# A change to a kernel

A Trainium2 kernel in raw Bass. Each change is traced through the code before it is run; then its result is given, and at the end why.

## The inputs

The reference program's inputs, by name, type and shape:

~~~text
x: float32 [4, 512, 256]
ctx_1024: float32 [4, 512, 256]
g_xattn: float32 [1]
g_ffn: float32 [1]
L0_xattn_Wq: float32 [256, 256]
L0_xattn_bq: float32 [256]
L0_xattn_Wk: float32 [256, 256]
L0_xattn_bk: float32 [256]
L0_xattn_Wv: float32 [256, 256]
L0_xattn_bv: float32 [256]
L0_xattn_Wf: float32 [16, 64]
L0_xattn_bf: float32 [64]
L0_xattn_Wo: float32 [256, 256]
L0_xattn_bo: float32 [256]
L0_ffn_index_b: int32 [512]
L0_ffn_index_t: int32 [512]
L0_ffn_sw1: float32 [128, 256]
L0_ffn_sb1: float32 [128]
L0_ffn_sw2: float32 [128, 256]
L0_ffn_sb2: float32 [128]
L0_ffn_sw3: float32 [256, 128]
L0_ffn_sb3: float32 [256]
L0_ffn_s_ln_g: float32 [128]
L0_ffn_s_ln_b: float32 [128]
L0_ffn_sg_w: float32 [1, 256]
L0_ffn_sg_b: float32 [1]
L0_ffn_eg_w: float32 [8, 256]
L0_ffn_eg_b: float32 [8]
L0_ffn_exp_bias: float32 [8]
L0_ffn_ew1: float32 [8, 128, 256]
L0_ffn_eb1: float32 [8, 128]
L0_ffn_ew2: float32 [8, 128, 256]
L0_ffn_eb2: float32 [8, 128]
L0_ffn_ew3: float32 [8, 256, 128]
L0_ffn_eb3: float32 [8, 256]
L0_ffn_sel_ln_g: float32 [128]
L0_ffn_sel_ln_b: float32 [128]
~~~

## The kernel

This version passes the check below. Parts that the changes do not touch are left out, as marked.

~~~python
from contextlib import ExitStack
import concourse.bass as bass
from concourse import mybir
P = 128
F32 = mybir.dt.float32
F32R = mybir.dt.float32r
BF16 = mybir.dt.bfloat16
I32 = mybir.dt.int32
U32 = mybir.dt.uint32
ALU = mybir.AluOpType
ACT = mybir.ActivationFunctionType
AX_X = mybir.AxisListType.X
LN_EPS = 1e-5
ATT_EPS = 1e-8
def flamingo_block(nc, x, ctx_t, w_q, w_k, w_v, w_o, w_f_diag, rows_a, rows_b, cols, sw12, sw3, w_gate, ew, eb, index,
                   ident, part_mask, out):
    NB, S, D = 4, 512, x.shape[1]
    N = NB * S
    T = S // P
    KD = D // P
    HD, FD = 16, w_f_diag.shape[1] // 8
    PAIRS = D // (2 * HD)
    PG = PAIRS // KD
    H = sw3.shape[0]
    E = w_gate.shape[1] - 1
    EP = E // 2
    MT = index.shape[2]
    M = MT * P
    EC = ew.shape[1]
    ECB = EC // NB
    assert 2 * FD == P and H == P and PG == 4 and T == 4 and MT == 4 and KD == 2 and ECB * NB == EC
    R_BV, R_BF, R_BO, R_GX = 0, D, D + FD, 2 * D + FD
    R_SB, R_GB, R_XB = 0, 2 * H + D, 2 * H + D + E + 1
    C_BQ, C_BK, C_BF, C_SG, C_SB, C_EG, C_EB = 0, 2, 4, 5, 6, 7, 8
    scratch_x1 = nc.dram_tensor("scratch_x1", (N, D), F32).ap()
    scratch_sh = nc.dram_tensor("scratch_sh", (N, D), F32).ap()
    def by_tile(a):
        return a.rearrange("(g p) d -> p g d", p=P)
    def by_k(a):
        return a.rearrange("(k p) n -> p k n", p=P)
    with ExitStack() as ctx:
        def sb(name, shape, dt=F32):
            return ctx.enter_context(nc.sbuf_tensor(name, shape, dt))
        def sb_split(name, shape):
            return sb(name + "_hi", shape, F32R), sb(name + "_lo", shape, F32R)
        def sem(name):
            return ctx.enter_context(nc.semaphore(name))
        wq2, wk2, wv2, wo2 = (sb_split(n, [P, KD, D]) for n in ("wq", "wk", "wv", "wo"))
        wf2 = sb_split("wf", [P, 8 * FD])
        sw12_2 = sb_split("sw12s", [P, KD, 2 * H])
# ... lines 51 to 69 left out
        xs = sb("xs", [P, NB * T, D])
        x1 = xs
        ctx_sb = sb("ctx_sb", [P, KD, S])
        ctx2 = sb_split("ctx", [P, KD, S])
        kT2 = sb_split("kT", [P, KD, S])
        vv = sb("vv", [P, T, D])
        x_cur = sb("x_cur", [P, T, D])
# ... lines 77 to 79 left out
        xnT2 = sb_split("xnT", [P, KD, S])
# ... lines 81 to 105 left out
        nm3 = sb("nm3", [P, T])
        rs3 = sb("rs3", [P, T])
        xg, shg = (qf[:, 2 * n:2 * n + 2, :].rearrange("p a n -> p (a n)").rearrange("p (t d) -> p t d", t=MT)
                   for n in range(2))
        ebs = qf[:, 4:8, :]
        xgn, base, fin = xs[:, 0:4, :], xs[:, 4:8, :], xs[:, 8:12, :]
        acc_h, acc_y = xs[:, 12:16, :], ctx_sb[:].rearrange("p k (n d) -> p (k n) d", d=D)
        part_h = (x_cur[:], at[:].rearrange("p k (n d) -> p (k n) d", d=D))
        part_y = (xn[:], ew_st[:, 0:2, :].rearrange("p k (n d) -> p (k n) d", d=D))
        xgT2 = kT2
        sgm, hum, hzm, znm = (vv[:, n, :].rearrange("p (i h) -> p i h", i=2) for n in range(4))
        zfm = kf_sum[:, S:S + 2 * P].rearrange("p (i q) -> p i q", i=2)
        zTm2 = tuple(a[:, 1, :].rearrange("p (i q) -> p i q", q=P) for a in aT2)
        idx_i = sb("idx_i", [P, 2, MT], I32)
        idf = sb("idf", [P, 8, MT])
        gidx = sb("gidx", [P, MT], U32)
        sidx = sb("sidx", [P, MT], U32)
        stg = sb("stg", [P, MT, 6])
        mvg = sb("mvg", [P, MT, 2])
# ... lines 125 to 146 left out
        bank = [ctx.enter_context(nc.psum_tensor(f"bank{i}", [P, 512], F32)) for i in range(8)]
        down_bank = [bank[n] for n in (5, 6, 7, 5, 6, 7, 5, 6, 0, 1, 2, 3, 5, 6, 7, 0)]
        down_before = [max((v for v in range(u) if down_bank[v] is down_bank[u]), default=None) for u in range(16)]
        def halves(b):
            return b[:].rearrange("p (t d) -> p t d", t=2)
        def quarters(b):
            return b[:].rearrange("p (t d) -> p t d", t=4)
# ... lines 154 to 161 left out
        x_cur_in, cur_ready, held, pool_held, act_held = (
            sem(n) for n in ("x_cur_in", "cur_ready", "held", "pool_held", "act_held"))
        (w_hi, w_lo, ctx0_hi, ctx_hi, ctx_ready, ew_hi, ew_lo, kT_hi, kT_ready, xnT_hi, xnT_ready, qT_hi, qT_ready,
         aT_hi, aT_ready) = (
            sem(n) for n in ("w_hi", "w_lo", "ctx0_hi", "ctx_hi", "ctx_ready", "ew_hi", "ew_lo", "kT_hi", "kT_ready",
                             "xnT_hi", "xnT_ready", "qT_hi", "qT_ready", "aT_hi", "aT_ready"))
        pe_k, pe_v, pe_xt, pe_q, pe_kf, pe_qf, pe_kv, pe_kvt, pe_den, pe_num, pe_wo = (
            sem(n) for n in ("pe_k", "pe_v", "pe_xt", "pe_q", "pe_kf", "pe_qf", "pe_kv", "pe_kvt", "pe_den", "pe_num", "pe_wo"))
        (xn_ready, xb_ready, v_ready, kf_added, kf_ready, kfs_part, kfs_ready, qf_ready, kvs_ready, kvd_zero, kvd_ready,
         den_ready, rden_ready, at_ready, x1_ready) = (
            sem(n) for n in ("xn_ready", "xb_ready", "v_ready", "kf_added", "kf_ready", "kfs_part", "kfs_ready",
                             "qf_ready", "kvs_ready", "kvd_zero", "kvd_ready", "den_ready", "rden_ready", "at_ready",
                             "x1_ready"))
        st2_ready, mv2_ready = (sem(n) for n in ("st2_ready", "mv2_ready"))
        pe_h, pe_zt, pe_y = (sem(n) for n in ("pe_h", "pe_zt", "pe_y"))
        (sg_ready, hu_ready, hz_ready, st3_ready, mv3_ready, ve3_ready, rs3_ready,
         zn_ready, z_hi, zT_ready, sh_ready, yo_ready) = (
            sem(n) for n in ("sg_ready", "hu_ready", "hz_ready", "st3_ready",
                             "mv3_ready", "ve3_ready", "rs3_ready", "zn_ready", "z_hi", "zT_ready", "sh_ready",
                             "yo_ready"))
        idx_step, idx_ready, dve_g, rsg_ready, xgn_ready, pe_xgt, xgT_hi, xgT_ready, pe_gate, gate_added, sc_ready = (
            sem(n) for n in ("idx_step", "idx_ready", "dve_g", "rsg_ready", "xgn_ready", "pe_xgt", "xgT_hi", "xgT_ready",
                             "pe_gate", "gate_added", "sc_ready"))
        rank_ready, route_step, dif_ready, swt_ready, oh_ready, oh3_ready, pe_oht, ohT_ready, pe_eb, ebs_ready = (
            sem(n) for n in ("rank_ready", "route_step", "dif_ready", "swt_ready", "oh_ready", "oh3_ready", "pe_oht",
                             "ohT_ready", "pe_eb", "ebs_ready"))
        cw_ready, base_step = sem("cw_ready"), sem("base_step")
        (h_pick, h_two, h_half, y_pick, y_two, y_half, f_step) = (
            sem(n) for n in ("h_pick", "h_two", "h_half", "y_pick", "y_two", "y_half", "f_step"))
        h_sum, y_sum = sem("h_sum"), sem("y_sum")
        (pe_hm, h_part, hs_ready, sgm_ready, dve_m, ve_m_ready, rsm_ready, znm_ready, pe_ztm, zm_hi, zTm_ready,
# ... lines 193 to 196 left out
        def row(a, n):
            return rows_sb[:, a:a + n]
        def row2(a, n):
            return rows2_sb[:, a:a + n]
        def col(a):
            return cols_sb[:, a:a + 1]
        def bc(a, n):
            return a.unsqueeze(1).to_broadcast([P, n, a.shape[1]])
        def bcl(a, n):
            return a.unsqueeze(2).to_broadcast([P, a.shape[1], n])
        def staged(n, like):
            a = stage[:, n, :]
            return a.rearrange("p (k n) -> p k n", k=like.shape[1]) if len(like.shape) == 3 else a[:, 0:like.shape[1]]
        SPLITS = [(staged(n, w[0]), w, s_, v) for n, (w, s_, v) in enumerate(
# ... lines 211 to 214 left out
        def _(sp):
# ... lines 216 to 218 left out
            for k in range(KD):
                sp.dma_start(ctx_sb[:, k, :], ctx_v[:, k, 0:S]).then_inc((in_ctx_a, in_ctx_b)[k], 16)
            sp.dma_start(xs[:, 0:T, :], xv[:, 0:T, :]).then_inc(in_x0, 16)
            for n in range(1, 4):
                src = (w_v, w_q, w_f_diag)[n - 1]
                sp.dma_start(SPLITS[n][0], src if n == 3 else by_k(src)).then_inc(SPLITS[n][2], 16)
            sp.dma_start(rows_sb[:], rows_a.partition_broadcast(P)).then_inc(in_rows, 16)
            sp.dma_start(rows2_sb[:], rows_b.partition_broadcast(P)).then_inc(in_moe, 16)
# ... lines 227 to 229 left out
            for n in range(3):
                sp.dma_start(eb_st[n * E:n * E + E, :], eb).then_inc(in_moe, 16)
            sp.dma_start(xs[:, T:NB * T, :], xv[:, T:NB * T, :]).then_inc(in_x, 16)
            sp.dma_start(ew_st[:], ew[:, 0:ECB, :]).then_inc(in_ew, 16)
            sp.dma_start(wg_sb[:], by_k(w_gate)).then_inc(in_wg, 16)
            s1, s2, o = by_tile(scratch_x1), by_tile(scratch_sh), by_tile(out)
            def load_cur(b):
                sp.dma_start(x_cur[:], xs[:, bass.ds(b * T, T), :]).then_inc(x_cur_in, 16)
            def load_batch(b):
                sp.wait_ge(ctx_ready, b + 1)
                sp.dma_start(ctx_sb[:], ctx_v[:, :, bass.ds(b * S, S)]).then_inc(in_ctx, 16)
                sp.wait_ge(ew_lo, ECB * b)
                sp.dma_start(ew_st[:], ew[:, bass.ds(b * ECB, ECB), :]).then_inc(in_ew, 16)
            def store_x1(b):
                sp.wait_ge(x1_ready, 2 * b + 2)
                sp.dma_start(s1[:, bass.ds(b * T, T), :], x1[:, bass.ds(b * T, T), :]).then_inc(x1_stored, 16)
            sp.wait_ge(in_x, 16)
            load_cur(1)
            with sp.Fori(1, NB - 1) as b:
                load_batch(b)
                sp.wait_ge(xn_ready, 4 * b + 4)
                load_cur(b + 1)
            load_batch(NB - 1)
            store_x1(0)
            with sp.Fori(0, NB - 1) as b:
                sp.wait_ge(xn_ready, 4 * b + 4 * NB)
                load_cur(b)
                store_x1(b + 1)
            sp.wait_ge(xn_ready, 8 * NB - 4)
            load_cur(NB - 1)
            with sp.Fori(0, NB) as b:
                sp.wait_ge(sh_ready, 2 * b + 4)
                sp.dma_start(s2[:, bass.ds(b * T, T), :], sh).then_inc(sh_stored, 16)
                sp.wait_ge(yo_ready, 2 * b + 4)
                sp.dma_start(o[:, bass.ds(b * T, T), :], yo).then_inc(out_stored, 16)
            sp.wait_ge(scattered, 16 * MT)
        @block.tensor
        def _(pe):
            def mm3(dst, lhs, rhs, start, stop):
                pe.matmul(dst, lhs[0], rhs[0], start=start, stop=False)
                pe.matmul(dst, lhs[1], rhs[0], start=False, stop=False)
                return pe.matmul(dst, lhs[0], rhs[1], start=False, stop=stop)
            def cut(pair, *at):
                return tuple(a[at] for a in pair)
            ALL = slice(None)
            def tok(t):
                return slice(t * P, (t + 1) * P)
            def transposes(src, dst, k, done):
                for t in range(T):
                    last = pe.transpose(dst[:, t * P:(t + 1) * P], src[:, t, k * P:(k + 1) * P], ident_sb[:])
                last.then_inc(done, 1)
            def rows_t(n, waits, into=(bank[0], bank[1])):
                pe.wait_ge(xn_ready, 4 * n + 4)
                for k in range(KD):
                    if waits:
                        pe.wait_ge(xnT_hi, 2 * n - 1 + k)
                    transposes(xn, into[k], k, pe_xt)
            def out_proj(b, dsts):
                pe.wait_ge(aT_ready, 2 * b + 2)
                for n, dst in enumerate(dsts):
                    for t in (2 * n, 2 * n + 1):
                        for k in range(KD):
                            last = mm3(halves(dst)[:, t % 2, :], cut(aT2, ALL, k, tok(t)), cut(wo2, ALL, k),
                                       k == 0, k == KD - 1)
                    last.then_inc(pe_wo, 1)
            def key_features(b, j):
                t, c = j // 2, j % 2
                mm3(bank[2 + j % 4][:], cut(kT2, ALL, c, tok(t)), cut(wf2, ALL), True, True).then_inc(pe_kf, 1)
            def query_features(b, p):
                if p < 4:
                    pe.wait_ge(kf_added, 8 * b + p + 5)
                else:
                    pe.wait_ge(qf_ready, 8 * b + p - 3)
                mm3(bank[2 + p % 4][:], cut(wf2, ALL, slice((p % PG) * P, (p % PG + 1) * P)), cut(qT2, ALL, p // PG),
                    True, True).then_inc(pe_qf, 1)
            def attention(b, first):
                if first:
# ... lines 307 to 318 left out
                for n in range(2):
                    if not first:
                        pe.wait_ge(xnT_hi, 2 * b + 1 + n)
                    for t in (2 * n, 2 * n + 1):
                        for k in range(KD):
# ... lines 324 to 333 left out
                if first:
                    pe.wait_ge(w_lo, W_Q)
                pe.wait_ge(xnT_ready, 2 * b + 2)
                for m in range(KD):
                    pe.wait_ge(kT_hi, 2 * b + 1 + m)
# ... lines 339 to 385 left out
                for n in (1, 0):
                    for c in range(KD):
                        if n:
                            pe.wait_ge(qf_ready, 8 * b + 6 + 2 * c)
                        for g in range(PG):
                            last = pe.matmul(bank[2 + 2 * c + n][32 * g:32 * g + 32, :], kvd[:, KD * n + c, g, :],
                                             qf[:, PG * c + g, :], start=True, stop=True)
                        last.then_inc(pe_den if n else pe_num, 1)
            attention(0, True)
            pe.wait_ge(w_lo, W_O)
            with pe.Fori(1, NB) as b:
                attention(b, False)
            def bias(dst, at_):
                pe.matmul(dst, ones3[:], bias3[:, at_:at_ + 256], start=True, stop=False)
            def ffn_up(b, n):
                for t in (2 * n, 2 * n + 1):
                    dst = halves(bank[6 + n])[:, t % 2, :]
                    bias(dst, R_SB)
                    for k in range(KD):
                        last = mm3(dst, cut(xnT2, ALL, k, tok(t)), cut(sw12_2, ALL, k), False, k == KD - 1)
                last.then_inc(pe_h, 1)
            def up_again(b):
                pe.wait_ge(xnT_ready, 2 * NB + 2 * b + 2)
                for n in range(2):
                    pe.wait_ge(hz_ready, 2 * b - 1 + n)
                    ffn_up(b, n)
            def z_t(b):
                pe.wait_ge(zn_ready, 4 * b + 4)
                for t in range(T):
                    last = pe.transpose(bank[4][:, t * P:(t + 1) * P], zn[:, t, :], ident_sb[:])
                last.then_inc(pe_zt, 1)
            def ffn_down(b):
                pe.wait_ge(zT_ready, b + 1)
                pe.wait_ge(x1_ready, 2 * NB)
                for n in range(2):
                    pe.wait_ge(sh_ready, 2 * b + 1 + n)
                    pe.wait_ge(yo_ready, 2 * b + 1 + n)
                    for t in (2 * n, 2 * n + 1):
                        dst = halves(bank[2 + n])[:, t % 2, :]
                        bias(dst, R_SB + 2 * H)
                        last = mm3(dst, cut(zT2, ALL, tok(t)), cut(sw3_2, ALL), False, True)
                    last.then_inc(pe_y, 1)
            pe.wait_ge(w_lo, W_SW3)
            pe.wait_ge(bf_consts, 3)
            pe.wait_ge(parts, 5)
            pe.wait_ge(xnT_ready, 2 * NB + 2)
            ffn_up(0, 0)
            ffn_up(0, 1)
            rows_t(NB + 1, True)
            out_proj(NB - 1, (bank[2], bank[3]))
            up_again(1)
            with pe.Fori(1, NB - 1) as b:
                rows_t(b + (NB + 1), True)
                z_t(b - 1)
                up_again(b + 1)
                ffn_down(b - 1)
            z_t(NB - 2)
            ffn_down(NB - 2)
            pe.wait_ge(xgn_ready, 1)
            for k in range(KD):
                transposes(xgn, bank[k], k, pe_xgt)
            z_t(NB - 1)
            pe.wait_ge(xgT_hi, KD)
            pe.wait_ge(in_wg, 16)
            pe.wait_ge(hz_ready, 2 * NB)
            for t in range(MT):
                for k in range(KD):
# ... lines 453 to 455 left out
            def expert_up(t, j):
                if t and j < 2:
                    pe.wait_ge(h_pick, 4 * (t - 1) + 2 * j + 2)
                elif t:
                    pe.wait_ge(h_part, 4 * (t - 1) + 2 * j - 2)
                for k in range(KD):
                    last = mm3(bank[j][:], cut(xgT2, ALL, k, tok(t)), cut(ew2, ALL, k * EP + j), k == 0, k == KD - 1)
                last.then_inc(pe_hm, 1)
            def expert_bias(t):
                if t:
                    pe.wait_ge(ebs_ready, t)
                pe.matmul(bank[7][:], ohT[:, t, :], eb3p[:], start=True, stop=True).then_inc(pe_eb, 1)
            def z_expert_t(t):
                pe.wait_ge(znm_ready, t + 1)
                if t:
                    pe.wait_ge(zm_hi, t)
                else:
                    pe.wait_ge(z_hi, NB)
                pe.transpose(bank[4][:, 0:P], znm[:, t % 2, :], ident_sb[:]).then_inc(pe_ztm, 1)
# ... lines 475 to 521 left out
        def _(act):
            act.sem_inc(sh_ready, 2)
            act.sem_inc(sh_stored, 16)
            def weight_hi(n):
                st, w, s_, v = SPLITS[n]
                act.wait_ge(s_, v)
                act.activation(w[0][:], st, ACT.Copy).then_inc(w_hi, 1)
            def split_evac(dst, m, src, hi_sem, b=None):
                kw = {} if b is None else {"bias": b}
                f = ACT.Copy if b is None else ACT.Identity
                act.activation(dst[0][:, m, :], src[:], f, **kw)
                act.activation(full[:, m, :], src[:], f, **kw).then_inc(hi_sem, 1)
            weight_hi(0)
            for k in range(KD):
                act.wait_ge((in_ctx_a, in_ctx_b)[k], 16)
                act.activation(ctx2[0][:, k, :], ctx_sb[:, k, :], ACT.Copy).then_inc(ctx0_hi, 1)
            for n in range(1, 4):
                weight_hi(n)
            def rows_evac(n, low_taken, total, src=(bank[0], bank[1])):
                for k in range(KD):
                    act.wait_ge(pe_xt, 2 * n + 1 + k)
                    act.wait_ge(low_taken, total + k)
                    split_evac(xnT2, k, src[k], xnT_hi)
            def keys_evac(b, first):
                for m in range(KD):
                    act.wait_ge(pe_k, 2 * b + 1 + m)
                    if not first:
                        act.wait_ge(xnT_ready, 2 * b + 1 + m)
                    split_evac(kT2, m, bank[6 + m], kT_hi, col(C_BK + m))
            def output_hi(b, v_total):
                act.wait_ge(pe_v, v_total)
                act.sem_inc(act_held, 1)
                for c in range(KD):
                    act.wait_ge(at_ready, 2 * b + 1 + c)
                    act.activation(aT2[0][:, c, :], at[:, c, :], ACT.Copy).then_inc(aT_hi, 1)
            def expert_hi(b):
                act.wait_ge(in_ew, 16 * b + 16)
                act.sem_inc(act_held, 1)
                for n in range(ECB):
                    act.activation(ew2[0][:, b * ECB + n, :], ew_st[:, n, :], ACT.Copy).then_inc(ew_hi, 1)
            def attention(b, first):
                if first:
                    act.wait_ge(in_rows, 16)
# ... lines 565 to 575 left out
                for m in range(KD):
                    act.wait_ge(pe_q, 2 * b + 1 + m)
                    if first:
                        act.wait_ge(xnT_ready, 1 + m)
                    else:
                        act.wait_ge(kT_ready, 2 * b + 1 + m)
# ... lines 582 to 586 left out
                for p in range(PAIRS):
                    if p == 2:
                        expert_hi(b)
                    if p == 6:
                        act.wait_ge(pe_kv, b + 1)
                        act.activation(kvs[:], quarters(bank[6]), ACT.Copy).then_inc(kvs_ready, 1)
                    act.wait_ge(pe_qf, 8 * b + p + 1)
                    if first and p == 0:
                        act.wait_ge(w_lo, W_SW3)
                    act.activation(qf[:, p, :], bank[2 + p % 4][:], ACT.Relu, bias=col(C_BF)).then_inc(qf_ready, 1)
                rows_evac(b + 1, qT_ready, 2 * b + 1)
                for c in range(KD):
                    act.wait_ge(pe_den, 2 * b + c + 1)
                    if first and c == 0:
                        act.wait_ge(bf_consts, 1)
                    act.activation(at[:, c, :], bank[3 + 2 * c][:], ACT.Identity, bias=att_eps[:]).then_inc(den_ready, 1)
            attention(0, True)
            with act.Fori(1, NB) as b:
                attention(b, False)
            def rows_hi(n):
                for k in range(KD):
                    act.wait_ge(pe_xt, 2 * n + 1 + k)
                    act.activation(xnT2[0][:, k, :], bank[k][:], ACT.Copy).then_inc(xnT_hi, 1)
            def gate_sigmoid(b, n, first=False):
                act.wait_ge(pe_h, 2 * b + 1 + n)
                if not first:
                    act.wait_ge(hz_ready, 2 * b)
                act.activation(sg[:, 2 * n:2 * n + 2, :], halves(bank[6 + n])[:, :, 0:H], ACT.Sigmoid).then_inc(sg_ready, 1)
            def z_evac(b):
                act.wait_ge(pe_zt, b + 1)
                act.activation(z_full, bank[4][:], ACT.Identity, bias=col(C_SB), scale=col(C_SG))
                act.activation(zT2[0], bank[4][:], ACT.Identity, bias=col(C_SB), scale=col(C_SG)).then_inc(z_hi, 1)
            def shared_evac(b):
                for n in range(2):
                    act.wait_ge(pe_y, 2 * b + 1 + n)
                    act.wait_ge(sh_stored, 16 * b + 16)
                    act.activation(sh[:, 2 * n:2 * n + 2, :], halves(bank[2 + n]), ACT.Copy).then_inc(sh_ready, 1)
            output_hi(NB - 1, 2 * NB)
            gate_sigmoid(0, 0, True)
            gate_sigmoid(0, 1, True)
            rows_evac(NB + 1, xnT_ready, 2 * NB + 1)
            gate_sigmoid(1, 0)
            gate_sigmoid(1, 1)
            with act.Fori(1, NB - 1) as b:
                rows_hi(b + (NB + 1))
                z_evac(b - 1)
                gate_sigmoid(b + 1, 0)
                gate_sigmoid(b + 1, 1)
                shared_evac(b - 1)
            z_evac(NB - 2)
            for k in range(KD):
                act.wait_ge(pe_xgt, k + 1)
                act.activation(full[:, k, :], bank[k][:], ACT.Copy)
                act.activation(xgT2[0][:, k, :], bank[k][:], ACT.Copy).then_inc(xgT_hi, 1)
            shared_evac(NB - 2)
            z_evac(NB - 1)
            act.wait_ge(gate_added, 1)
            act.activation(sc[:], lg[:], ACT.Sigmoid).then_inc(sc_ready, 1)
            act.wait_ge(pe_oht, 1)
            act.activation(ohT[:], bank[7][:].bitcast(BF16)[0:3 * E, 0:MT * P].rearrange("p (t q) -> p t q", t=MT),
                           ACT.Copy).then_inc(ohT_ready, 1)
            act.wait_ge(dif_ready, 1)
            act.activation(swt[:, 0, :], dif[:], ACT.Sigmoid).then_inc(swt_ready, 1)
            act.activation(swt[:, 1, :], dif[:], ACT.Sigmoid, scale=-1.0).then_inc(swt_ready, 1)
            shared_evac(NB - 1)
            def pick(t, banks, made, dst, free, done):
                if t >= 2:
                    act.wait_ge(free, t - 1)
                for j in range(2):
                    act.wait_ge(made, EP * t + j + 1)
                    for par in range(2):
                        act.activation(dst[t % 2][:, 2 * j + par, :], halves(banks(j))[:, par, :], ACT.Copy,
                                       scale=oh[:, t, 2 * j + par:2 * j + par + 1]).then_inc(done, 1)
            def pick_hidden(t):
                pick(t, lambda j: bank[j], pe_hm, part_h, hs_ready, h_pick)
            def pick_down(t):
                pick(t, lambda j: down_bank[EP * t + j], pe_ym, part_y, fin_ready, y_pick)
            def expert_bias(t):
                act.wait_ge(pe_eb, t + 1)
                act.activation(ebs[:, t, :], bank[7][:], ACT.Copy).then_inc(ebs_ready, 1)
            def expert_gate(t):
                act.wait_ge(hs_ready, t + 1)
                act.activation(sgm[:, t % 2, :], acc_h[:, 2 * (t % 2), 0:H], ACT.Sigmoid).then_inc(sgm_ready, 1)
            def expert_z(t):
                act.wait_ge(pe_ztm, t + 1)
                if t >= 2:
                    act.wait_ge(zTm_ready, t - 1)
                    act.wait_ge(pe_ym, EP * (t - 1))
                act.activation(zfm[:, t % 2, :], bank[4][:, 0:P], ACT.Identity, bias=col(C_EB), scale=col(C_EG))
                act.activation(zTm2[0][:, t % 2, :], bank[4][:, 0:P], ACT.Identity, bias=col(C_EB), scale=col(C_EG))\
                   .then_inc(zm_hi, 1)
# ... lines 678 to 693 left out
        def _(dve):
            def low(dst, whole, hi, done):
                return dve.tensor_tensor(dst, whole, hi.bitcast(F32), ALU.subtract).then_inc(done, 1)
            def stats(src, st, mv, n, st_sem, mv_sem, total, by_register):
                for t in range(n):
                    last = dve.bn_stats(st[:, t, :], src(t))
                last.then_inc(st_sem, 1)
                aggregate(st, mv, n, st_sem, mv_sem, total, total, by_register)
            def aggregate(st, mv, n, st_sem, mv_sem, st_total, mv_total, by_register):
                dve.wait_ge(st_sem, st_total)
                if by_register:
                    dve.sem_inc(held, 1)
                for t in range(n):
                    last = dve.bn_aggr(mv[:, t, :], st[:, t, :])
                last.then_inc(mv_sem, 1)
                dve.wait_ge(mv_sem, mv_total)
            def weight_lo(n):
                st, w, s_, v = SPLITS[n]
                dve.wait_ge(w_hi, n + 1)
                low(w[1][:], st, w[0][:], w_lo)
            def x_stats(b):
                stats(lambda t: xs[:, T * b + t, :], st1[:, T * b:T * b + T, :], mv1[:, T * b:T * b + T, :], T,
                      st1_ready, mv1_ready, b + 1, False)
                dve.tensor_scalar(ve[:, T * b:T * b + T], mv1[:, T * b:T * b + T, 1], LN_EPS, None, ALU.add)\
                   .then_inc(ve_ready, 1)
                dve.tensor_scalar(nm[:, T * b:T * b + T], mv1[:, T * b:T * b + T, 0], -1.0, None, ALU.mult)\
                   .then_inc(ve_ready, 1)
            def bf16_parts(whole, dst, m1, m2, count):
                for n, m in enumerate((m1, m2)):
                    dve.tensor_copy(dst, whole).then_inc(parts, 1)
                    dve.wait_ge(parts, count + 2 * n + 1)
                    dve.scalar_tensor_tensor(whole, dst, m, whole, ALU.mult, ALU.add).then_inc(parts, 1)
                    dve.wait_ge(parts, count + 2 * n + 2)
                dve.tensor_copy(dst, whole).then_inc(parts, 1)
            dve.sem_inc(yo_ready, 2)
            dve.sem_inc(out_stored, 16)
# ... lines 730 to 734 left out
            def link(sem_, ins):
                step[0] += 1
                ins.then_inc(sem_, 1)
                dve.wait_ge(sem_, step[0])
# ... lines 739 to 755 left out
            dve.wait_ge(tanh_ready, 1)
            dve.tensor_scalar(tbo[:], row(R_BO, D), tanh_g[:, 0:1], None, ALU.mult).then_inc(tbo_ready, 1)
            dve.wait_ge(in_rows, 16)
            dve.wait_ge(kvd_zero, 1)
            def output_lo(b):
                for c in range(KD):
                    dve.wait_ge(aT_hi, 2 * b + c + 1)
                    low(aT2[1][:, c, :], at[:, c, :], aT2[0][:, c, :], aT_ready)
            def residual(b, srcs):
                for n, src in enumerate(srcs):
                    dve.wait_ge(xb_ready, b + 1)
                    dve.wait_ge(pe_wo, 2 * b + 1 + n)
                    rows = bass.ds(b * T + 2 * n, 2)
                    dve.scalar_tensor_tensor(x1[:, rows, :], halves(src), tanh_g[:, 0:1], xs[:, rows, :], ALU.mult, ALU.add)\
                       .then_inc(x1_ready, 1)
            def x1_stats(b):
                dve.wait_ge(x1_ready, 2 * b + 2)
                dve.sem_inc(held, 1)
                stats(lambda t: x1[:, b * T + t, :], st2, mv2, T, st2_ready, mv2_ready, b + 1, True)
                rows = bass.ds(b * T + NB * T, T)
                dve.tensor_scalar(ve[:, rows], mv2[:, :, 1], LN_EPS, None, ALU.add).then_inc(ve_ready, 1)
                dve.tensor_scalar(nm[:, rows], mv2[:, :, 0], -1.0, None, ALU.mult).then_inc(ve_ready, 1)
                dve.wait_ge(ve_ready, 2 * b + 2 * NB + 2)
            def index_rows():
# ... lines 780 to 796 left out
            def attention(b, first):
# ... lines 798 to 822 left out
                for a in range(2):
                    dve.tensor_copy(dst[64 * a:64 * a + 64, :, HD * a:HD * a + HD],
                                    src[64 * a:64 * a + 64, :, HD * a:HD * a + HD]).then_inc(kvd_ready, 1)
                if first:
                    index_rows()
                for c in range(KD):
                    dve.wait_ge(den_ready, 2 * b + c + 1)
                    dve.reciprocal(at[:, c, :], at[:, c, :]).then_inc(rden_ready, 1)
                    dve.wait_ge(rden_ready, 2 * b + c + 1)
                    dve.wait_ge(pe_num, 2 * b + c + 1)
                    dve.tensor_tensor(at[:, c, :], bank[2 + 2 * c][:], at[:, c, :], ALU.mult).then_inc(at_ready, 1)
            attention(0, True)
            with dve.Fori(1, NB) as b:
                attention(b, False)
            output_lo(NB - 1)
            def swiglu(b):
                for n in range(2):
                    dve.wait_ge(sg_ready, 2 * b + 1 + n)
                    two = slice(2 * n, 2 * n + 2)
                    dve.tensor_tensor(hu[:, two, :], halves(bank[6 + n])[:, :, 0:H], sg[:, two, :], ALU.mult)\
                       .then_inc(hu_ready, 1)
                for n in range(2):
                    two = slice(2 * n, 2 * n + 2)
                    dve.wait_ge(hu_ready, 2 * b + 1 + n)
                    dve.tensor_tensor(hz[:, two, :], halves(bank[6 + n])[:, :, H:2 * H], hu[:, two, :], ALU.mult)\
                       .then_inc(hz_ready, 1)
            def swiglu_stats(b):
                dve.wait_ge(hz_ready, 2 * b + 2)
                dve.sem_inc(held, 1)
                stats(lambda t: hz[:, t, :], st3, mv3, T, st3_ready, mv3_ready, b + 1, True)
                dve.tensor_scalar(ve3[:], mv3[:, :, 1], LN_EPS, None, ALU.add).then_inc(ve3_ready, 1)
                dve.tensor_scalar(nm3[:], mv3[:, :, 0], -1.0, None, ALU.mult).then_inc(ve3_ready, 1)
            def swiglu_norm(b, first):
                dve.wait_ge(rs3_ready, b + 1)
                dve.wait_ge(ve3_ready, 2 * b + 2)
                if not first:
                    dve.wait_ge(pe_zt, b)
                for t in range(T):
                    dve.tensor_scalar(zn[:, t, :], hz[:, t, :], nm3[:, t:t + 1], rs3[:, t:t + 1], ALU.add, ALU.mult)\
                       .then_inc(zn_ready, 1)
            def rows_lo(n):
                for k in range(KD):
                    dve.wait_ge(xnT_hi, 2 * n + 1 + k)
                    low(xnT2[1][:, k, :], bank[k][:], xnT2[0][:, k, :], xnT_ready)
            def shared_out(b):
                for n in range(2):
                    dve.wait_ge(sh_ready, 2 * b + 3 + n)
                    dve.wait_ge(out_stored, 16 * b + 16)
                    dve.scalar_tensor_tensor(yo[:, 2 * n:2 * n + 2, :], halves(bank[2 + n]), tanh_g[:, 1:2],
                                             x1[:, bass.ds(b * T + 2 * n, 2), :], ALU.mult, ALU.add).then_inc(yo_ready, 1)
            swiglu(0)
            swiglu_stats(0)
            residual(NB - 1, (bank[2], bank[3]))
            swiglu_norm(0, True)
            x1_stats(NB - 1)
            swiglu(1)
            with dve.Fori(1, NB - 1) as b:
                rows_lo(b + (NB + 1))
                swiglu_stats(b)
                swiglu_norm(b, False)
                swiglu(b + 1)
                shared_out(b - 1)
            step[0] = 0
            dve.wait_ge(xg_in, 16 * MT)
            for t in range(MT):
                last = dve.bn_stats(stg[:, t, :], xg[:, t, :])
            link(dve_g, last)
            for t in range(MT):
                last = dve.bn_aggr(mvg[:, t, :], stg[:, t, :])
            link(dve_g, last)
            link(dve_g, dve.tensor_scalar(veg[:], mvg[:, :, 1], LN_EPS, None, ALU.add))
            link(dve_g, dve.tensor_scalar(nmg[:], mvg[:, :, 0], -1.0, None, ALU.mult))
            swiglu_stats(NB - 1)
            dve.wait_ge(rsg_ready, 1)
            for t in range(MT):
# ... lines 898 to 924 left out
            dve.wait_ge(swt_ready, 2)
            dve.tensor_scalar(cw[:], swt[:], tanh_g[:, 1:2], None, ALU.mult).then_inc(cw_ready, 1)
            def select(t, banks, made, start, acc, done, rest, rest_half, total_sem):
                for j in (2, 3):
# ... lines 929 to 947 left out
            def expert_hidden(t):
# ... lines 949 to 957 left out
                link(dve_m, dve.bn_aggr(mvm[:, t, :], stm[:, t, :]))
                dve.tensor_scalar(vem[:, t:t + 1], mvm[:, t, 1:2], LN_EPS, None, ALU.add).then_inc(ve_m_ready, 1)
                link(dve_m, dve.tensor_scalar(nmm[:, t:t + 1], mvm[:, t, 0:1], -1.0, None, ALU.mult))
            def expert_norm(t):
                i = t % 2
                dve.wait_ge(rsm_ready, t + 1)
                if t >= 2:
                    dve.wait_ge(pe_ztm, t - 1)
                dve.tensor_scalar(znm[:, i, :], hzm[:, i, :], nmm[:, t:t + 1], rsm[:, t:t + 1], ALU.add, ALU.mult)\
                   .then_inc(znm_ready, 1)
            def combine(t):
                select(t, lambda j: down_bank[EP * t + j], pe_ym, ebs[:, t, 2 * H:2 * H + D], acc_y, y_part,
                       part_y, y_half, y_sum).then_inc(f_step, 1)
                dve.wait_ge(f_step, t + 1)
                dve.wait_ge(base_ready, t + 1)
                dve.scalar_tensor_tensor(fin[:, t, :], acc_y[:, 2 * (t % 2), :], cw[:, 0, t:t + 1], base[:, t, :],
                                         ALU.mult, ALU.add).then_inc(fin_ready, 1)
# ... lines 975 to 983 left out
        def _(pool):
# ... lines 985 to 987 left out
            pool.dma_start(pm_sb[:], part_mask).then_inc(in_pm, 16)
            def norm_prepare(n):
                pool.wait_ge(ve_ready, 2 * n + 2)
                pool.sem_inc(pool_held, 1)
                rows = bass.ds(n * T, T)
                pool.tensor_tensor(rs_cur[:], ve[:, rows], neg_half[:, 0:T], ALU.pow).then_inc(cur_ready, 1)
                pool.tensor_tensor(nm_cur[:], nm[:, rows], ones_sb[:, 0:T], ALU.mult).then_inc(cur_ready, 1)
            def norm_rows(n, src):
                pool.wait_ge(cur_ready, 2 * n + 2)
                if src is x_cur:
                    pool.wait_ge(x_cur_in, 16 * n)
                    pool.wait_ge(pe_xt, 2 * n)
                pool.sem_inc(pool_held, 1)
                for t in range(T):
                    pool.tensor_scalar(xn[:, t, :], src[:, t, :], nm_cur[:, t:t + 1], rs_cur[:, t:t + 1],
                                       ALU.add, ALU.mult).then_inc(xn_ready, 1)
                pool.wait_ge(xn_ready, 4 * n + 4)
                pool.sem_inc(pool_held, 1)
            def low(pair, m, b, hi_sem, done):
                pool.wait_ge(hi_sem, 2 * b + 1 + m)
                pool.tensor_tensor(pair[1][:, m, :], full[:, m, :], pair[0][:, m, :].bitcast(F32), ALU.subtract)\
                    .then_inc(done, 1)
            def attention(b, first):
# ... lines 1011 to 1023 left out
                for pair, hi_sem, done in (*(order if first else order[::-1]), (qT2, qT_hi, qT_ready)):
                    if first and pair is qT2:
                        pool.wait_ge(tbo_ready, 1)
                        pool.tensor_tensor(xs[:, rows, :], xs[:, rows, :], bc(tbo[:], T), ALU.add).then_inc(xb_ready, 1)
                    for m in range(KD):
                        low(pair, m, b, hi_sem, done)
                if not first:
                    pool.tensor_tensor(xs[:, rows, :], xs[:, rows, :], bc(tbo[:], T), ALU.add).then_inc(xb_ready, 1)
                    norm_prepare(b + 1)
                pool.wait_ge(kf_ready, 8 * b + 4)
                pool.tensor_tensor(kf_sum[:], kf[:, 0, :], kf[:, 1, :], ALU.add).then_inc(kfs_part, 1)
                for t in (2, 3):
                    pool.wait_ge(kfs_part, 2 * b + t - 1)
                    pool.wait_ge(kf_ready, 8 * b + 2 * t + 2)
                    pool.tensor_tensor(kf_sum[:], kf_sum[:], kf[:, t, :], ALU.add)\
                        .then_inc(kfs_part if t == 2 else kfs_ready, 1)
                if first:
                    norm_prepare(1)
                norm_rows(b + 1, x_cur)
            attention(0, True)
            with pool.Fori(1, NB) as b:
                attention(b, False)
            def rs3_pow(b):
                pool.wait_ge(ve3_ready, 2 * b + 2)
                pool.tensor_tensor(rs3[:], ve3[:], neg_half[:, 0:T], ALU.pow).then_inc(rs3_ready, 1)
            def z_low(b):
                pool.wait_ge(z_hi, b + 1)
                pool.tensor_tensor(zT2[1], z_full, zT2[0].bitcast(F32), ALU.subtract).then_inc(zT_ready, 1)
            def norm(n):
                norm_prepare(n)
                norm_rows(n, x_cur)
            def rows_low(n):
                for m in range(KD):
                    low(xnT2, m, n, xnT_hi, xnT_ready)
            rows_low(NB)
            norm(NB + 1)
            rows_low(NB + 1)
            rs3_pow(0)
            norm(NB + 2)
            norm_prepare(NB + 3)
            z_low(0)
            rs3_pow(1)
            norm_rows(NB + 3, x_cur)
            pool.wait_ge(x1_stored, 16 * NB)
            pool.wait_ge(idx_ready, 1)
            for t in range(MT):
                pool.indirect_dma_start(xg[:, t, :], None, scratch_x1, bass.IndirectOffsetOnAxis(ap=gidx[:, t:t + 1], axis=0))\
                    .then_inc(xg_in, 16)
            z_low(1)
            rs3_pow(2)
            z_low(2)
            pool.wait_ge(dve_g, 3)
            pool.tensor_tensor(rsg[:], veg[:], neg_half[:, 0:MT], ALU.pow).then_inc(rsg_ready, 1)
            rs3_pow(3)
            z_low(3)
            def expert_scale(t):
                pool.wait_ge(ve_m_ready, t + 1)
                pool.tensor_tensor(rsm[:, t:t + 1], vem[:, t:t + 1], neg_half[:, 0:1], ALU.pow).then_inc(rsm_ready, 1)
            def z_expert_low(t):
                pool.wait_ge(zm_hi, t + 1)
                pool.tensor_tensor(zTm2[1][:, t % 2, :], zfm[:, t % 2, :], zTm2[0][:, t % 2, :].bitcast(F32),
                                   ALU.subtract).then_inc(zTm_ready, 1)
            def half(t, part, picked, two, done):
                rows = part[t % 2]
                pool.wait_ge(picked, 4 * t + 4)
                pool.tensor_tensor(rows[:, 0:2, :], rows[:, 0:2, :], rows[:, 2:4, :], ALU.add).then_inc(two, 1)
                pool.wait_ge(two, t + 1)
                pool.tensor_tensor(rows[:, 0, :], rows[:, 0, :], rows[:, 1, :], ALU.add).then_inc(done, 1)
            def half_hidden(t):
                half(t, part_h, h_pick, h_two, h_half)
            def half_down(t):
                half(t, part_y, y_pick, y_two, y_half)
            def base_rows(t):
                if t == 0:
                    pool.wait_ge(cw_ready, 1)
                    pool.wait_ge(shg_in, 16 * MT)
                pool.tensor_scalar(base[:, t, :], shg[:, t, :], cw[:, 1, t:t + 1], 0.0, ALU.mult, ALU.add)\
                    .then_inc(base_step, 1)
                pool.wait_ge(base_step, t + 1)
                pool.tensor_tensor(base[:, t, :], base[:, t, :], xg[:, t, :], ALU.add).then_inc(base_ready, 1)
            def scatter(t):
                pool.wait_ge(fin_ready, t + 1)
                if t == 0:
                    pool.wait_ge(out_stored, 16 * NB + 16)
                pool.indirect_dma_start(out, bass.IndirectOffsetOnAxis(ap=sidx[:, t:t + 1], axis=0), fin[:, t, :], None,
                                        bounds_check=N - 1, oob_is_err=False).then_inc(scattered, 16)
            def gather_shared(t):
                pool.indirect_dma_start(shg[:, t, :], None, scratch_sh, bass.IndirectOffsetOnAxis(ap=gidx[:, t:t + 1], axis=0))\
                    .then_inc(shg_in, 16)
# ... lines 1113 to 1141 left out
def kernel(**inputs):
# ... lines 1143 to 1147 left out
    NB, S, D = a["x"].shape
    HD, FD = a["Wf"].shape
    E, H = a["eb1"].shape
    M = a["index_b"].shape[0]
# ... lines 1152 to 1156 left out
    cols = np.stack([a["bq"][:P], a["bq"][P:], a["bk"][:P], a["bk"][P:], np.tile(a["bf"], 2), a["s_ln_g"],
# ... lines 1158 to 1180 left out
    args = [nc.dram_tensor(k, v.shape, mybir.dt.from_np(v.dtype), kind="ExternalInput").ap() for k, v in arrays.items()]
    out = nc.dram_tensor("out", (NB * S, D), F32, kind="ExternalOutput").ap()
# ... lines 1183 to 1186 left out
~~~

## The check

Each version is built for the chip and then run in the instruction-level simulator with its race detector on. The run must end, and the outputs must be finite and agree with the reference within bounds. A version can fail by a data race, a semaphore race, a deadlock, NaN or inf, wrong values, a read of memory that it has not written, or a refusal by the build. The simulator fills memory that was never written with NaN and refuses most reads of bytes that still belong to an earlier tile.

## Change 1, to the kernel above

~~~diff
--- before.py
+++ after.py
@@ -112,6 +112,7 @@
         acc_h, acc_y = xs[:, 12:16, :], ctx_sb[:].rearrange("p k (n d) -> p (k n) d", d=D)
         part_h = (x_cur[:], at[:].rearrange("p k (n d) -> p (k n) d", d=D))
         part_y = (xn[:], ew_st[:, 0:2, :].rearrange("p k (n d) -> p (k n) d", d=D))
+        ffn_rows2 = (xnT2, kT2, xnT2, kT2)
         xgT2 = kT2
         sgm, hum, hzm, znm = (vv[:, n, :].rearrange("p (i h) -> p i h", i=2) for n in range(4))
         zfm = kf_sum[:, S:S + 2 * P].rearrange("p (i q) -> p i q", i=2)
@@ -251,12 +252,11 @@
                 load_cur(b + 1)
             load_batch(NB - 1)
             store_x1(0)
-            with sp.Fori(0, NB - 1) as b:
+            with sp.Fori(0, 2) as b:
                 sp.wait_ge(xn_ready, 4 * b + 4 * NB)
                 load_cur(b)
                 store_x1(b + 1)
-            sp.wait_ge(xn_ready, 8 * NB - 4)
-            load_cur(NB - 1)
+            store_x1(NB - 1)
             with sp.Fori(0, NB) as b:
                 sp.wait_ge(sh_ready, 2 * b + 4)
                 sp.dma_start(s2[:, bass.ds(b * T, T), :], sh).then_inc(sh_stored, 16)
@@ -402,7 +402,7 @@
                     dst = halves(bank[6 + n])[:, t % 2, :]
                     bias(dst, R_SB)
                     for k in range(KD):
-                        last = mm3(dst, cut(xnT2, ALL, k, tok(t)), cut(sw12_2, ALL, k), False, k == KD - 1)
+                        last = mm3(dst, cut(ffn_rows2[b], ALL, k, tok(t)), cut(sw12_2, ALL, k), False, k == KD - 1)
                 last.then_inc(pe_h, 1)
             def up_again(b):
                 pe.wait_ge(xnT_ready, 2 * NB + 2 * b + 2)
@@ -432,15 +432,19 @@
             ffn_up(0, 0)
             ffn_up(0, 1)
             rows_t(NB + 1, True)
+            rows_t(NB + 2, True)
             out_proj(NB - 1, (bank[2], bank[3]))
             up_again(1)
-            with pe.Fori(1, NB - 1) as b:
-                rows_t(b + (NB + 1), True)
-                z_t(b - 1)
-                up_again(b + 1)
-                ffn_down(b - 1)
-            z_t(NB - 2)
-            ffn_down(NB - 2)
+            z_t(0)
+            up_again(2)
+            pe.wait_ge(xnT_ready, 2 * NB + 6)
+            rows_t(NB + 3, True)
+            ffn_down(0)
+            z_t(1)
+            up_again(3)
+            ffn_down(1)
+            z_t(2)
+            ffn_down(2)
             pe.wait_ge(xgn_ready, 1)
             for k in range(KD):
                 transposes(xgn, bank[k], k, pe_xgt)
@@ -537,21 +541,23 @@
                 act.activation(ctx2[0][:, k, :], ctx_sb[:, k, :], ACT.Copy).then_inc(ctx0_hi, 1)
             for n in range(1, 4):
                 weight_hi(n)
-            def rows_evac(n, low_taken, total, src=(bank[0], bank[1])):
+            def rows_evac(n, low_taken, total, src=(bank[0], bank[1]), dst=xnT2):
                 for k in range(KD):
                     act.wait_ge(pe_xt, 2 * n + 1 + k)
                     act.wait_ge(low_taken, total + k)
-                    split_evac(xnT2, k, src[k], xnT_hi)
+                    split_evac(dst, k, src[k], xnT_hi)
             def keys_evac(b, first):
                 for m in range(KD):
                     act.wait_ge(pe_k, 2 * b + 1 + m)
                     if not first:
                         act.wait_ge(xnT_ready, 2 * b + 1 + m)
                     split_evac(kT2, m, bank[6 + m], kT_hi, col(C_BK + m))
-            def output_hi(b, v_total):
+            def output_hi(b, v_total, between=None):
                 act.wait_ge(pe_v, v_total)
                 act.sem_inc(act_held, 1)
                 for c in range(KD):
+                    if c and between is not None:
+                        between()
                     act.wait_ge(at_ready, 2 * b + 1 + c)
                     act.activation(aT2[0][:, c, :], at[:, c, :], ACT.Copy).then_inc(aT_hi, 1)
             def expert_hi(b):
@@ -606,7 +612,7 @@
             def rows_hi(n):
                 for k in range(KD):
                     act.wait_ge(pe_xt, 2 * n + 1 + k)
-                    act.activation(xnT2[0][:, k, :], bank[k][:], ACT.Copy).then_inc(xnT_hi, 1)
+                    act.activation(ffn_rows2[n - NB][0][:, k, :], bank[k][:], ACT.Copy).then_inc(xnT_hi, 1)
             def gate_sigmoid(b, n, first=False):
                 act.wait_ge(pe_h, 2 * b + 1 + n)
                 if not first:
@@ -621,18 +627,23 @@
                     act.wait_ge(pe_y, 2 * b + 1 + n)
                     act.wait_ge(sh_stored, 16 * b + 16)
                     act.activation(sh[:, 2 * n:2 * n + 2, :], halves(bank[2 + n]), ACT.Copy).then_inc(sh_ready, 1)
-            output_hi(NB - 1, 2 * NB)
-            gate_sigmoid(0, 0, True)
-            gate_sigmoid(0, 1, True)
-            rows_evac(NB + 1, xnT_ready, 2 * NB + 1)
+            def first_gates():
+                gate_sigmoid(0, 0, True)
+                gate_sigmoid(0, 1, True)
+                rows_evac(NB + 1, xnT_ready, 2 * NB + 1, dst=kT2)
+            output_hi(NB - 1, 2 * NB, first_gates)
+            rows_hi(NB + 2)
             gate_sigmoid(1, 0)
             gate_sigmoid(1, 1)
-            with act.Fori(1, NB - 1) as b:
-                rows_hi(b + (NB + 1))
-                z_evac(b - 1)
-                gate_sigmoid(b + 1, 0)
-                gate_sigmoid(b + 1, 1)
-                shared_evac(b - 1)
+            z_evac(0)
+            gate_sigmoid(2, 0)
+            gate_sigmoid(2, 1)
+            rows_hi(NB + 3)
+            shared_evac(0)
+            z_evac(1)
+            gate_sigmoid(3, 0)
+            gate_sigmoid(3, 1)
+            shared_evac(1)
             z_evac(NB - 2)
             for k in range(KD):
                 act.wait_ge(pe_xgt, k + 1)
@@ -837,12 +848,10 @@
             output_lo(NB - 1)
             def swiglu(b):
                 for n in range(2):
+                    two = slice(2 * n, 2 * n + 2)
                     dve.wait_ge(sg_ready, 2 * b + 1 + n)
-                    two = slice(2 * n, 2 * n + 2)
                     dve.tensor_tensor(hu[:, two, :], halves(bank[6 + n])[:, :, 0:H], sg[:, two, :], ALU.mult)\
                        .then_inc(hu_ready, 1)
-                for n in range(2):
-                    two = slice(2 * n, 2 * n + 2)
                     dve.wait_ge(hu_ready, 2 * b + 1 + n)
                     dve.tensor_tensor(hz[:, two, :], halves(bank[6 + n])[:, :, H:2 * H], hu[:, two, :], ALU.mult)\
                        .then_inc(hz_ready, 1)
@@ -863,7 +872,8 @@
             def rows_lo(n):
                 for k in range(KD):
                     dve.wait_ge(xnT_hi, 2 * n + 1 + k)
-                    low(xnT2[1][:, k, :], bank[k][:], xnT2[0][:, k, :], xnT_ready)
+                    rows2 = ffn_rows2[n - NB]
+                    low(rows2[1][:, k, :], bank[k][:], rows2[0][:, k, :], xnT_ready)
             def shared_out(b):
                 for n in range(2):
                     dve.wait_ge(sh_ready, 2 * b + 3 + n)
@@ -872,16 +882,20 @@
                                              x1[:, bass.ds(b * T + 2 * n, 2), :], ALU.mult, ALU.add).then_inc(yo_ready, 1)
             swiglu(0)
             swiglu_stats(0)
+            rows_lo(NB + 2)
             residual(NB - 1, (bank[2], bank[3]))
             swiglu_norm(0, True)
+            swiglu(1)
             x1_stats(NB - 1)
-            swiglu(1)
-            with dve.Fori(1, NB - 1) as b:
-                rows_lo(b + (NB + 1))
-                swiglu_stats(b)
-                swiglu_norm(b, False)
-                swiglu(b + 1)
-                shared_out(b - 1)
+            swiglu_stats(1)
+            swiglu_norm(1, False)
+            swiglu(2)
+            rows_lo(NB + 3)
+            swiglu_stats(2)
+            shared_out(0)
+            swiglu_norm(2, False)
+            swiglu(3)
+            shared_out(1)
             step[0] = 0
             dve.wait_ge(xg_in, 16 * MT)
             for t in range(MT):
@@ -996,6 +1010,7 @@
                 pool.wait_ge(cur_ready, 2 * n + 2)
                 if src is x_cur:
                     pool.wait_ge(x_cur_in, 16 * n)
+                if src is not xs:
                     pool.wait_ge(pe_xt, 2 * n)
                 pool.sem_inc(pool_held, 1)
                 for t in range(T):
@@ -1049,21 +1064,18 @@
             def z_low(b):
                 pool.wait_ge(z_hi, b + 1)
                 pool.tensor_tensor(zT2[1], z_full, zT2[0].bitcast(F32), ALU.subtract).then_inc(zT_ready, 1)
-            def norm(n):
-                norm_prepare(n)
-                norm_rows(n, x_cur)
             def rows_low(n):
                 for m in range(KD):
-                    low(xnT2, m, n, xnT_hi, xnT_ready)
+                    low(ffn_rows2[n - NB], m, n, xnT_hi, xnT_ready)
             rows_low(NB)
-            norm(NB + 1)
+            norm_prepare(NB + 2)
+            norm_rows(NB + 2, x1[:, 2 * T:3 * T, :])
             rows_low(NB + 1)
             rs3_pow(0)
-            norm(NB + 2)
+            z_low(0)
             norm_prepare(NB + 3)
-            z_low(0)
             rs3_pow(1)
-            norm_rows(NB + 3, x_cur)
+            norm_rows(NB + 3, x1[:, 3 * T:4 * T, :])
             pool.wait_ge(x1_stored, 16 * NB)
             pool.wait_ge(idx_ready, 1)
             for t in range(MT):
~~~

### Trace

1. Hunks in order.
 - Alias tuple `ffn_rows2 = (xnT2, kT2, xnT2, kT2)`, no new memory.
 - SP: the second loop runs b = 0, 1 with `load_cur(b)` and `store_x1(b + 1)`, then a lone `store_x1(NB - 1)`. The `load_cur` calls for 2 and 3 go, with the waits `xn_ready` 24 and 28.
 - PE: `ffn_up` reads `ffn_rows2[b]`. The loop is unrolled; `rows_t(NB + 2)` moves ahead of `out_proj`, and `rows_t(NB + 3)` follows `up_again(2)`. Banks 0 to 4, 6 and 7; semaphores `pe_xt`, `pe_h`, `pe_zt`, `pe_y`.
 - ACT: `rows_evac` takes a `dst`, `output_hi` takes `between`, `rows_hi` indexes the tuple, `first_gates` runs between the two columns of `output_hi(NB - 1)`, and the loop is unrolled.
 - DVE: `swiglu` is interleaved per half, `rows_lo` indexes the tuple, the order is changed and the loop unrolled.
 - Pool: `norm_rows` waits on `pe_xt` for every source but `xs`. `def norm` goes; `norm(NB + 1)` and `norm(NB + 2)` go; a prepare and rows pair for NB + 2 reads `x1[:, 2 * T:3 * T, :]`. `z_low(0)` moves, and NB + 3 reads `x1`.
 Parts of attention, expert_down, expert_hidden, index_rows, kernel and select are left out; the steps below use the printed lines.

2. Tuple indexing. `ffn_up` is called with Python integers 0, 1, 2, 3 once the PE loop is unrolled. `rows_hi`, `rows_lo` and `rows_low` are called with n - NB of 0, 1, 2 or 3. No register reaches a tuple index. `xnT2` and `kT2` have the same shape [P, KD, S] and dtype, so the operands stay legal. This closes.

3. SP loads. `x_cur_in` rises by 16 for `load_cur(1)`, then for batches 2 and 3 in the first Fori (48), then for `load_cur(0)` (64) and `load_cur(1)` (80). The norm that waits for 80 is n = 5, by `pool.wait_ge(x_cur_in, 16 * n)`. So SP still fetches batch 1 of x1 for n = NB + 1. Norms 6 and 7 now read `x1` directly and need no load. The SP waits are `xn_ready` 16 at b = 0 and 20 at b = 1. Question: who runs norm 5 on the data just loaded?

4. Pool norms, by hand. `attention(b, ...)` ends with `norm_rows(b + 1, x_cur)`, so b = 0, 1, 2, 3 give norms 1, 2, 3, 4. `norm_prepare(1)` belongs to the first trip and `norm_prepare(b + 1)` to trips 1 to 3, giving prepares 1 to 4. Prepare 0 lies among lines left out. Each prepare adds 2 to `cur_ready`: the two `.then_inc(cur_ready, 1)`. After prepare n the value is 2n + 2, which is what `pool.wait_ge(cur_ready, 2 * n + 2)` asks. After attention the counts are `cur_ready` 10 and `xn_ready` 20.
 In the passing code `norm(NB + 1)` then brought `cur_ready` to 12 and waited for 12, and its rows brought `xn_ready` to 24.

5. The tail after the change is `rows_low(NB)`, `norm_prepare(NB + 2)`, `norm_rows(NB + 2, ...)`, `rows_low(NB + 1)`. No call with NB + 1 as a norm is left in it, and no hunk adds one inside the Pool `attention`, so none moved there. Prepare 6 waits for `ve_ready` 14: 8 from the four `x_stats` and 2 from each of `x1_stats` 0, 1, 2. Batch 2's statistics precede the DVE tail, since only `x1_stats(NB - 1)` is called there, so that wait is met. Prepare 6 then raises `cur_ready` from 10 to 12. `norm_rows(6)` asks for 2 * 6 + 2 = 14. The next prepare, `norm_prepare(NB + 3)`, lies behind this wait on Pool's own stream. No printed increment of `cur_ready` lies on another engine.

6. Could a surplus from unseen lines fill the 14? The unseen lines are the same in both versions. Should the count be two higher, Pool would still stop at the next wait, `pool.wait_ge(pe_xt, 2 * n)` with n = 6, asking for 12. `pe_xt` gains 2 per `rows_t`; rows 0 to 4 give 10. The remaining two come from `rows_t(NB + 1, True)`, which starts with `pe.wait_ge(xn_ready, 4 * n + 4)`, that is 24. `xn_ready` stands at 20, and its next four increments are inside the norm that waits for `pe_xt` 12. So a cycle exists independently of `cur_ready`: Pool needs PE's rows 5, and PE needs four more normalised rows from Pool.

7. Other engines at that point. PE has done `ffn_up(0, 0)` and `ffn_up(0, 1)`, whose `xnT_ready` 10 came from `rows_low(NB)`, and stops in `rows_t(5)`. ACT does column 0 of `output_hi(3)`, then `gate_sigmoid(0, 0)` and `(0, 1)` on `pe_h` 1 and 2, then stops in `rows_evac(5)` at `act.wait_ge(pe_xt, 11)`. DVE's `output_lo(3)` gets `aT_hi` 7 and waits for 8, which lies behind ACT's stop. SP issues `load_cur(1)` at `xn_ready` 20; its `store_x1(NB - 1)` waits for `x1_ready` 8, which needs `residual(NB - 1, ...)` on DVE. No engine is left to break the chain.

8. Would `first_gates` between the columns be a cycle of its own? With norm 5 present, `gate_sigmoid(0, *)` needs only `pe_h`, and `rows_evac(5)` needs rows 5 and `xnT_ready` 9 and 10. Neither waits for `aT_hi` 8, and PE reaches `out_proj` only after both `rows_t` calls. Norm 6 reads batch 2, whose x1 was already finished. That order closes, so the hang is tied to the missing norm alone.

9. Does a race come before the hang? `kT2` would first be rewritten by `rows_evac(5)`, which is never reached. `rows_hi(6)` and `rows_lo(6)`, the new writers of `xnT2`, are not reached either. Prepare 6 overwrites `rs_cur` and `nm_cur`, which norm 4 read. Norm 4 ended with `pool.wait_ge(xn_ready, 4 * n + 4)`, so those reads have completed. The reads of banks 6 and 7 by the two gate activations follow `pe_h`, attached to the last matmul of each half. ACT's `at` reads are in order behind `at_ready`. The interleaved `swiglu` keeps `dve.wait_ge(hu_ready, 2 * b + 1 + n)` between the two operations, and is not reached before the stop.

10. Weighing. The missing norm for NB + 1 is certain on every schedule: `cur_ready` stops at 12 under a wait for 14, and behind it the `pe_xt` 12 and `xn_ready` 24 waits face each other. The new uses of `kT2` and `xnT2` lie after it and cannot fail first. The forecast is a deadlock, with Pool in `norm_rows(NB + 2, ...)` and PE in `rows_t(NB + 1, True)`.

Verdict before the run: it deadlocks (chance of passing: 3 in 100).

### Result

The version deadlocked.

~~~text
DeadlockException: Deadlock detected!
simulate(): machine quiescent with 10 timeline(s) still parked — deadlock:
  Core 0: PL waits for an instruction of its own.
  The program has branches, so an instruction said to be still to come may never run.
  Core 0: PL is stuck at I-2530 (EventSemaphore, just before kernel.py:1017): cur_ready (Sem134) is 12 and must be >= 14. PL I-2547 (TensorTensor, kernel.py:1007) would add 1, but comes 11 instructions after this wait, on the same engine; 1 more instruction would add to it.
  Core 0: SP is stuck at I-155 (DMACopy, kernel.py:246): x1_ready (Sem178) is 6 and must be >= 8. DVE I-1997 (TensorScalarPtr, kernel.py:780) would add 1, but comes 20 instructions after I-1967, where DVE is stuck; 1 more instruction would add to it.
  Core 0: PE is stuck at I-689 (EventSemaphore, just before kernel.py:279): xn_ready (Sem164) is 20 and must be >= 24. PL I-2531 (TensorScalarPtr, kernel.py:1017) would add 1, but comes 1 instruction after I-2530, where PL is stuck; 7 more instructions would add to it.
  Core 0: DVE is stuck at I-1967 (TensorTensor, kernel.py:707): aT_hi (Sem151) is 7 and must be >= 8. ACT I-1437 (Activation, kernel.py:562) would add 1, but comes 6 instruc
~~~

## Trying a fix

Steps 4 to 6 found it: PL's `cur_ready` is 12 under a wait for 14, and PE's `xn_ready` is 20 under a wait for 24. Norm `NB + 1` must return, with `rows_low(NB + 1)` ahead of norm `NB + 2` to order the `xnT_ready` increments.

~~~diff
--- before.py
+++ after.py
@@ -1069,7 +1069,9 @@
                     low(ffn_rows2[n - NB], m, n, xnT_hi, xnT_ready)
             rows_low(NB)
+            norm_prepare(NB + 1)
+            norm_rows(NB + 1, x_cur)
+            rows_low(NB + 1)
             norm_prepare(NB + 2)
             norm_rows(NB + 2, x1[:, 2 * T:3 * T, :])
-            rows_low(NB + 1)
             rs3_pow(0)
             z_low(0)
~~~

Norm 5 brings `cur_ready` to 12 and `xn_ready` to 24, so PE passes `rows_t(5)` and norm 6 follows. Were `rows_low(5)` left behind norm 6, DVE's `rows_lo(6)` could fill PE's wait for `xnT_ready` 12; the new order puts Pool's two increments first. ACT reaches `rows_evac(5)` without norm 6, so no cycle forms. Earlier `sg` writes over storage declared on left-out lines remain a risk, but passing is likely. Chance of passing: 83 in 100.

The patched version passed the check.

The run confirms that restoring norm 5 lets the program finish (not run on a chip), so the patch cures the deadlock. It did not test the move of `rows_low(NB + 1)` alone, so the cause's "must" is unproven for that half. The move gives up norm 6 ahead of those low parts; a DVE wait for `xnT_ready` 12 before `rows_lo(NB + 2)` would order the increments too. The guess about `sg` storage did no harm.

## Why change 1 failed

The rule comes from the code and the message: a wait whose only remaining increments follow it on the same engine never passes. Before the change, `norm(NB + 1)` supplied the prepare and the rows that the later absolute waits count. The Trainium skill's hang page names an unsatisfiable set of semaphore waits as a cause of kernel hangs, so a chip would hang too (not run there).

The trace in hindsight. Step 5 decided it, and step 7's stops of PE, DVE and SP hold.

Step 6 assumed from unseen attention lines that rows 0 to 4 give `pe_xt` 10, and step 4 placed prepare 0 among left-out lines; the reported `cur_ready` of 12 settles the latter. Step 9 says that `rows_evac(5)` is never reached, against step 7: by the printed code ACT enters it and stops at its first wait, for `pe_xt` 11, so only its writes are never reached.

One later risk went unnamed in step 9. In the failing version Pool's `rows_low(NB + 1)` and DVE's `rows_lo(NB + 2)` both increment `xnT_ready`, and no printed wait puts Pool's increments first. By the printed lines `up_again(1)`, waiting for 12, might be met by DVE's. The deadlock came earlier. The patched version puts Pool's first, but no run tested the failing order with norm 5 restored.

To carry over. When an unrolled pipeline replaces or drops a numbered call, list the indices still called and compare each absolute wait such as `2 * n + 2` with the increments issued before it.
